# A change to a kernel

A Trainium2 kernel in raw Bass. Each change is traced through the code before it is run; then its result is given, and at the end why.

## The inputs

The reference program's inputs, by name, type and shape:

~~~text
r_dense_features: float32 [2048, 128]
ids: int32 [2048, 26]
tbl_0: float32 [12500, 128]
tbl_1: float32 [1000, 128]
tbl_2: float32 [12500, 128]
tbl_3: float32 [1000, 128]
tbl_4: float32 [125000, 128]
tbl_5: float32 [1000, 128]
tbl_6: float32 [1000, 128]
tbl_7: float32 [1000, 128]
tbl_8: float32 [1000, 128]
tbl_9: float32 [1000, 128]
tbl_10: float32 [12500, 128]
tbl_11: float32 [1000, 128]
tbl_12: float32 [12500, 128]
tbl_13: float32 [1000, 128]
tbl_14: float32 [12500, 128]
tbl_15: float32 [1250, 128]
tbl_16: float32 [1250, 128]
tbl_17: float32 [12500, 128]
tbl_18: float32 [1250, 128]
tbl_19: float32 [1000, 128]
tbl_20: float32 [12500, 128]
tbl_21: float32 [1000, 128]
tbl_22: float32 [12500, 128]
tbl_23: float32 [1250, 128]
tbl_24: float32 [12500, 128]
tbl_25: float32 [1000, 128]
W_top1: float32 [607, 512]
b_top1: float32 [512]
W_top2: float32 [512, 256]
b_top2: float32 [256]
W_top3: float32 [256, 1]
~~~

## The kernel

This version passes the check below. Parts that the changes do not touch are left out, as marked.

~~~python
from contextlib import ExitStack
import concourse.bass as bass
from concourse import mybir
F32 = mybir.dt.float32
F32R = mybir.dt.float32r
I32 = mybir.dt.int32
ALU = mybir.AluOpType
ACT = mybir.ActivationFunctionType
P = 128
QUAD = 32
PER = P // QUAD
TILES = 2
BANK = 512
NUM_TABLES = 26
SELECTED = [1, 3, 5, 6, 7, 8, 9, 11, 13, 19]
GATHERED = [f for f in range(NUM_TABLES) if f not in SELECTED]
def dlrm_kernel(nc: bass.Bass, dense, gathered_ids, selected_ids, tables, W1, b1, W2, b2, W3, out):
    B, D = dense.shape
    NT = len(tables)
    F = NT + 1
    H1, H2 = W1.shape[1], W2.shape[1]
    PAIRS = F * (F - 1) // 2
    MACRO = TILES * P
    NM = B // MACRO
    KC = next(k for k in range(1, 9) if PAIRS % k == 0 and PAIRS // k <= P)
    KP = PAIRS // KC
    N1, N2 = H1 // P, H2 // P
    GROUPS = MACRO // PER
    first_pair = [f * F - f * (f + 1) // 2 for f in range(F)]
    assert D == P and F <= QUAD and MACRO <= BANK and (N1, N2) == (4, 2)
    NS = len(SELECTED)
    NG = len(GATHERED)
    SROWS = tables[SELECTED[0]].shape[0]
    VC = 8
    VK = SROWS // VC
    assert all(tables[f].shape[0] == SROWS for f in SELECTED) and VK * VC == SROWS and VK <= P
    HALF = VC // 2
    HOTS = 2
    IDS = 5
    assert NS % IDS == 0 and NS % 2 == 0
    PARTS = ("hi", "lo")
    slots = list(range(1 + NG))
    groups = [slots[i:i + 4] for i in range(0, 1 + NG, 4)]
    NGR = len(groups)
    UNIT_BANKS = 2
    PER_BANK = 4
    UNIT = UNIT_BANKS * PER_BANK
    UNITS = P // PER // UNIT
    SW = PER * F
    EARLY = 2
    X_ORDER = ([("rows", 0, 2), ("table", 0), ("rows", 0, 3), ("table", 1), ("rows", 0, 4), ("table", 2),
# ... lines 52 to 54 left out
    X_USES = len(X_ORDER)
    assert X_USES % 2 == 0 and X_USES == 2 * NGR + NS and NGR == 5
    def is_last(m):
        return isinstance(m, int) and m == NM - 1
    def x_use(m, *step):
        if step[0] == "rows" and step[1] == 0 and step[2] < EARLY:
            return step[2] - EARLY
        return [use for use in X_ORDER if use[0] != "table" or not is_last(m)].index(step)
    def x_before(m, k, i=None):
        first = NS + EARLY + k
        return m * X_USES + first if i is None else m * (X_USES // 2) + (first + 1 - i) // 2
    def x_bank_of(k):
        return (NS + EARLY + k) % 2
    def start_use(j):
        return j - EARLY - NS
    def x_end(m, t):
        return x_use(m, "rows", t, NGR - 1) + 1
    assert F % 2 == 1 and 2 * GROUPS == P
    pair_banks = [list(range(f, min(f + 8, F - 1), 2)) for f in range(0, F - 1, 8)]
    Q_CHUNK = len(pair_banks)
    Q_H1 = Q_CHUNK + KC
    Q_H2 = Q_H1 + N1
    Q_Y = Q_H2 + N2
    T_USES = Q_Y + 1
    assert T_USES % 2 == 0
    def tail_at(m, q):
        if is_last(m):
            return q % 4, m * (T_USES // 2) + (q // 4 + 1) if q % 4 < 2 else q // 4
        return q % 2, m * (T_USES // 2) + (q // 2 + 1)
    GATHERS = TILES * NG
    TICKS = 2 * NS + 2 * TILES * UNITS + (KC - 1) + N1 + N2
    PACE_LEAD = 2
    with ExitStack() as ctx:
        def sb(name, shape, dt=F32):
            return ctx.enter_context(nc.sbuf_tensor(name, shape, dt))
        def ps(name, shape):
            return ctx.enter_context(nc.psum_tensor(name, shape, F32))
        def sem(name):
            return ctx.enter_context(nc.semaphore(name))
        with nc.sbuf_tensor("stage", [P, 2 * N1 * MACRO + 2 * KC * MACRO], F32) as stage:
            pass
        h1 = sb("h1", [P, 2, N1, MACRO], F32R)
        pairs_t = sb("pairs_t", [P, 2, KC, MACRO], F32R)
        ident = sb("ident", [P, P])
        ids_sb = sb("ids_sb", [P, B // P, NG], I32)
        rows = [sb(f"rows{t}", [P, 1 + NG, D]) for t in range(TILES)]
        x = sb("x", [D, MACRO, QUAD])
        dense_t = [sb(f"dense_t_{part}", [D, PER, GROUPS], F32R) for part in PARTS]
        gram = sb("gram", [P, F - 1, GROUPS])
        pairs = sb("pairs", [GROUPS, PER, PAIRS])
        w1d = [sb(f"w1d_{part}", [P, H1], F32R) for part in PARTS]
        w1p = [sb(f"w1p_{part}", [KP + 1, KC, H1], F32R) for part in PARTS]
        w2 = [sb(f"w2_{part}", [P, N1, H2], F32R) for part in PARTS]
        w3 = sb("w3", [P, N2])
        bias2 = sb("bias2", [P, N2])
        h2 = sb("h2", [P, N2, MACRO])
        y = sb("y", [GROUPS, NM, PER])
        table_hi = [sb(f"table_hi{j}", [VK, VC, D], F32R) for j in range(NS)]
        table_lo = [sb(f"table_lo{j}", [VK, VC, D], F32R) for j in range(NS)]
        picked = sb("picked", [D, NS, MACRO])
# ... lines 115 to 118 left out
        RAW = VC * D
        x1_flat = x[:, P:, :].rearrange("d b f -> d (b f)")
        h1_stage = stage[:, 0:2 * N1 * MACRO]
        raw_homes = ([x1_flat[0:VK, i * RAW:(i + 1) * RAW] for i in range(4)]
                     + [h1_stage[0:VK, i * RAW:(i + 1) * RAW] for i in range(2)])
        RAWS = len(raw_homes)
        table_raw = [home.rearrange("k (c d) -> k c d", c=VC) for home in raw_homes]
        raw_at = [0, 1, 2, 3, 4, 5, 0, 1, 2, 3]
        raw_use = [raw_at[:j].count(raw_at[j]) for j in range(NS)]
        assert len(raw_at) == NS and 4 * RAW <= P * QUAD and RAW == 2 * H1 == N1 * H2
        w1a_raw = h1_stage[:, 0:H1]
        w1b_raw = h1_stage[:, H1:2 * H1]
        w2_raw = h1_stage[:, RAW:2 * RAW].rearrange("p (c n) -> p c n", c=N1)
# ... lines 132 to 134 left out
        gram_ps = [ps(f"gram_ps{i}", [P, UNIT_BANKS, BANK]) for i in range(2)]
        tail_ps = [ps(f"tail_ps{i}", [P, BANK]) for i in range(2)]
        tail_banks = tail_ps + [b[:].rearrange("p a b -> p (a b)") for b in x_ps]
        ids_loaded = [sem("ids_loaded_first"), sem("ids_loaded_rest")]
        dense_loaded = [sem(f"dense_loaded{t}") for t in range(TILES)]
        weights_loaded = sem("weights_loaded")
        raw_loaded = [sem(f"raw_loaded{i}") for i in range(RAWS)]
        hi_ready = sem("hi_ready")
        lo_ready = sem("lo_ready")
        ids_all_loaded = [sem(f"ids_all_loaded{i}") for i in range(IDS)]
        iota_ready = sem("iota_ready")
        rows_ready = sem("rows_ready")
        ident_ready = sem("ident_ready")
        pads_ready = sem("pads_ready")
        ones_ready = sem("ones_ready")
        w_summed = sem("w_summed")
        w_hi_ready = [sem("w_hi_ready_act"), sem("w_hi_ready_dve")]
        w_lo_ready = sem("w_lo_ready")
        gathered = [[sem(f"gathered{t}_{g}") for g in range(NGR)] for t in range(TILES)]
        hot_ready = sem("hot_ready")
# ... lines 155 to 157 left out
        joined = [sem(f"joined{t}") for t in range(TILES)]
# ... lines 159 to 161 left out
        h1_hi_moved = sem("h1_hi_moved")
        h1_split = sem("h1_split")
        gram_filled = sem("gram_filled")
        gram_moved = [sem("gram_moved_act"), sem("gram_moved_dve")]
        tail_begun = sem("tail_begun")
        tail_filled = sem("tail_filled")
        paced = sem("paced")
        tail_moved = [sem(f"tail_moved{i}") for i in range(4)]
        stored = sem("stored")
        def x_slots(t, s0, s1):
            return x[:, t * P:(t + 1) * P, s0:s1]
        def wait_tail_moved(eng, m, q):
            i, n = tail_at(m, q)
            eng.wait_ge(tail_moved[i], n + 1)
        def wait(eng, s, value):
            if not isinstance(value, int) or value > 0:
                eng.wait_ge(s, value)
        block = ctx.enter_context(nc.Block())
        @block.sync
        def _(sp):
            def load_dense(m, t):
                sp.dma_start(rows[t][:, 0, :], dense[bass.ds((m * TILES + t) * P, P), :]).then_inc(dense_loaded[t], 16)
            def load_ids_all(m, j):
                src = selected_ids[j:j + 1, bass.ds(m * MACRO, MACRO)]
                sp.dma_start(ids_all[:, j % IDS:j % IDS + 1, :],
                             src.partition_broadcast(VK)).then_inc(ids_all_loaded[j % IDS], 16)
            def load_weights():
                sp.wait_ge(hi_ready, 5)
                sp.wait_ge(lo_ready, 5)
                sp.dma_start(w1a_raw, W1[0:D, :]).then_inc(weights_loaded, 16)
                sp.dma_start(w1b_raw, W1[D + PAIRS:, :]).then_inc(weights_loaded, 16)
                sp.dma_start(w1p_raw[0:KP], W1[D:D + PAIRS, :].rearrange("(c k) n -> k c n", k=KP)).then_inc(
                    weights_loaded, 16)
                sp.dma_start(w1p_raw[KP:KP + 1, 0, :], b1.rearrange("(a n) -> a n", a=1)).then_inc(weights_loaded, 16)
                sp.wait_ge(hi_ready, 6)
                sp.wait_ge(lo_ready, 6)
                sp.dma_start(w2_raw, W2.rearrange("(c p) n -> p c n", p=P)).then_inc(weights_loaded, 16)
                sp.dma_start(w3[:], W3.rearrange("(c p) o -> p (c o)", p=P),
                             allow_slow_non_contiguous=True).then_inc(weights_loaded, 16)
                sp.dma_start(bias2[:], b2.rearrange("(c p) -> p c", p=P),
                             allow_slow_non_contiguous=True).then_inc(weights_loaded, 16)
            def load_ids(t0, t1, loaded):
                src = gathered_ids[t0 * P:t1 * P, :].rearrange("(t p) f -> p t f", p=P)
                sp.dma_start(ids_sb[:, t0:t1, :], src).then_inc(loaded, 16)
            load_ids(0, TILES, ids_loaded[0])
            for j in range(NS):
                if j >= IDS:
                    sp.wait_ge(hot_ready, 2 * (j - IDS + 1))
                load_ids_all(0, j)
                if raw_use[j] > 0:
                    earlier = max(i for i in range(j) if raw_at[i] == raw_at[j])
                    sp.wait_ge(hi_ready, earlier + 1)
                    sp.wait_ge(lo_ready, earlier + 1)
                src = tables[SELECTED[j]].rearrange("(k c) d -> k c d", c=VC)
                sp.dma_start(table_raw[raw_at[j]], src).then_inc(raw_loaded[raw_at[j]], 16)
                if j == 3:
                    for t in range(TILES):
                        load_dense(0, t)
                if j == 5:
                    load_ids(TILES, B // P, ids_loaded[1])
            load_weights()
            def next_inputs(m):
                for j in range(IDS):
                    sp.wait_ge(hot_ready, (m - 1) * (2 * NS) + 2 * (j + IDS + 1))
                    load_ids_all(m, j)
                for t in range(TILES):
                    if t == 0:
                        sp.wait_ge(x_filled, x_before(m - 1, x_use(m - 1, "rows", 0, 0) + 1))
                    else:
                        sp.wait_ge(x_filled, x_before(m - 1, x_use(m - 1, "rows", 1, 0) + 1))
                    load_dense(m, t)
                for j in range(IDS, NS):
                    sp.wait_ge(hot_ready, m * (2 * NS) + 2 * (j - IDS + 1))
                    load_ids_all(m, j)
            with sp.Fori(1, NM) as m:
                next_inputs(m)
            i, n = tail_at(NM - 1, Q_Y)
            sp.wait_ge(tail_moved[i], n + 1)
            sp.dma_start(out.rearrange("(m g s) o -> g m (s o)", m=NM, s=PER), y[:]).then_inc(stored, 16)
            sp.wait_ge(stored, 16)
        @block.gpsimd
        def _(pool):
            def gather_group(m, t, g):
                if m > 0:
                    pool.wait_ge(x_filled, x_before(m - 1, x_use(m - 1, "rows", t, g) + 1))
                for slot in groups[g]:
                    if slot > 0:
                        number = t * NG + slot - 1
                        pace = (m - 1) * TICKS + number * TICKS // GATHERS - PACE_LEAD + 1
                        if m > 0 and pace > 0:
                            pool.wait_ge(paced, pace)
                        pool.indirect_dma_start(
                            out=rows[t][:, slot, :], out_offset=None, in_=tables[GATHERED[slot - 1]],
                            in_offset=bass.IndirectOffsetOnAxis(ap=ids_sb[:, m * TILES + t, slot - 1:slot], axis=0)
                        ).then_inc(gathered[t][g], 16)
            pool.iota(row_i[:], pattern=[[1, VC]], base=0, channel_multiplier=VC).then_inc(iota_ready, 1)
            pool.memset(ident[:], 0.0).then_inc(ident_ready, 1)
            pool.wait_ge(ident_ready, 1)
            pool.affine_select(out=ident[:], in_=ident[:], compare_op=ALU.not_equal, fill=1.0, base=0,
                               pattern=[[-1, P]], channel_multiplier=1).then_inc(ident_ready, 1)
            pool.wait_ge(ids_loaded[0], 16)
            for g in range(NGR):
                gather_group(0, 0, g)
            for g in range(NGR):
                pool.wait_ge(x_filled, 2 * g + 1)
                gather_group(0, 1, g)
            pool.wait_ge(ids_loaded[1], 16)
            for m in range(1, NM):
                for t in range(TILES):
                    for g in range(NGR):
                        gather_group(m, t, g)
        @block.tensor
        def _(pe):
            def x_bank(m, k):
                i = x_bank_of(k)
                wait(pe, x_moved[i], x_before(m, k, i))
                return x_ps[i]
            def transposes(m, t, g):
                pe.wait_ge(gathered[t][g], (m + 1) * 16 * sum(slot > 0 for slot in groups[g]))
                if g == 0:
                    pe.wait_ge(dense_loaded[t], (m + 1) * 16)
                bank = x_bank(m, x_use(m, "rows", t, g))
                for j, slot in enumerate(groups[g]):
                    last = pe.transpose(bank[:, j, :], rows[t][:, slot, :], ident[:])
                last.then_inc(x_filled, 1)
            def select(m, j):
# ... lines 288 to 294 left out
                for c in range(VC):
                    if c % HALF == 0:
                        pe.wait_ge(hot_ready, (m + 1) * (2 * NS) + (2 * j + c // HALF + 1))
                    v = hot[c // HALF][:, c % HALF, :]
                    first = pe.matmul(bank, table_hi[j][:, c, :], v, start=(c == 0), stop=False)
# ... lines 300 to 302 left out
                    if c == HALF - 1:
                        last.then_inc(hot_read, 1)
                last.then_inc(x_filled, 1)
            def gram_products(m, t, u):
                if u == 0:
                    if isinstance(m, int) and m == 0:
                        pe.wait_ge(pads_ready, t + 1)
                    for i in range(2):
                        pe.wait_ge(x_moved[i], x_before(m, x_end(m, t), i))
                    pe.wait_ge(joined[t], m + 1)
                k = t * UNITS + u
                for e in range(2):
                    wait(pe, gram_moved[e], m * (TILES * UNITS) + (k - 1))
                for i in range(UNIT):
                    a = t * P + PER * (u * UNIT + i)
                    last = pe.matmul(
                        gram_ps[k % 2][:, i // PER_BANK, (i % PER_BANK) * SW:(i % PER_BANK + 1) * SW],
                        x[:, a:a + PER, :], x[:, a:a + PER, 0:F], start=True, stop=True)
                    if i % PER_BANK == PER_BANK // 2:
                        last.then_inc(paced, 1)
                last.then_inc(gram_filled, 1)
            def tail_bank(m, q):
                i, n = tail_at(m, q)
                wait(pe, tail_moved[i], n)
                return tail_banks[i]
            def tail_ready(m, q):
                for earlier in range(max(0, q - (4 if is_last(m) else 2)), q):
                    wait_tail_moved(pe, m, earlier)
            def pair_transposes(m, q):
                if q == 0:
                    for e in range(2):
                        pe.wait_ge(gram_moved[e], (m + 1) * (TILES * UNITS))
                bank = tail_bank(m, q)
                for j, f in enumerate(pair_banks[q]):
                    last = pe.transpose(bank[:, j * P:(j + 1) * P],
                                        gram[:, f:f + 2, :].rearrange("p f g -> p (f g)"), ident[:])
                last.then_inc(tail_filled, 1)
            def chunk_transposes(m, c):
                tail_ready(m, sum(first_pair[fs[0]] < (c + 1) * KP for fs in pair_banks))
                bank = tail_bank(m, Q_CHUNK + c)
                pe.sem_inc(tail_begun, 1)
                for s in range(PER):
                    last = pe.transpose(bank[0:KP, s * GROUPS:(s + 1) * GROUPS],
                                        pairs[:, s, c * KP:(c + 1) * KP], ident[0:GROUPS, 0:GROUPS])
                    if c > 0 and s == 0:
                        last.then_inc(paced, 1)
                last.then_inc(tail_filled, 1)
            def add_product(bank, w, v, start=False, stop=False):
                pe.matmul(bank, w[0], v[0], start=start, stop=False)
                pe.matmul(bank, w[0], v[1], start=False, stop=False)
                return pe.matmul(bank, w[1], v[0], start=False, stop=stop)
            def layer1(m, n):
                bank = tail_bank(m, Q_H1 + n)[:, 0:MACRO]
                cols = slice(n * P, (n + 1) * P)
                pe.wait_ge(dense_kept, m + 1)
                add_product(bank, [w[:, cols] for w in w1d], [v[:].rearrange("p s g -> p (s g)") for v in dense_t],
                            start=True)
                for c in range(KC):
                    wait_tail_moved(pe, m, Q_CHUNK + c)
                    k = slice(0, KP + (c == 0))
                    last = add_product(bank, [w[k, c, cols] for w in w1p], [pairs_t[k, i, c, :] for i in range(2)],
                                       stop=(c == KC - 1))
                    if c == 0:
                        last.then_inc(paced, 1)
                last.then_inc(tail_filled, 1)
            def layer2(m, n):
                bank = tail_bank(m, Q_H2 + n)[:, 0:MACRO]
                cols = slice(n * P, (n + 1) * P)
                for c in range(N1):
                    wait_tail_moved(pe, m, Q_H1 + c)
                    last = add_product(bank, [w[:, c, cols] for w in w2], [h1[:, i, c, :] for i in range(2)],
                                       start=(c == 0), stop=(c == N1 - 1))
                    if c == 1:
                        last.then_inc(paced, 1)
                last.then_inc(tail_filled, 1)
            def layer3(m):
                tail_ready(m, Q_Y)
                bank = tail_bank(m, Q_Y)
                for s in range(PER):
                    for c in range(N2):
                        last = pe.matmul(bank[0:GROUPS, s:s + 1], h2[:, c, s * GROUPS:(s + 1) * GROUPS],
                                         w3[:, c:c + 1], start=(c == 0), stop=(c == N2 - 1))
                last.then_inc(tail_filled, 1)
            def macro_tile(m, before, ahead):
                transposes(m, 0, 2)
# ... lines 388 to 455 left out
            pe.sem_inc(paced, KC - 1 + N1 + N2)
            macro_tile(0, False, True)
            pe.wait_ge(w_lo_ready, 4)
            pe.wait_ge(ones_ready, 1)
            with pe.Fori(1, NM - 1) as m:
                macro_tile(m, True, True)
            macro_tile(NM - 1, True, False)
# ... lines 463 to 468 left out
            for n in range(N2):
                layer2(NM - 1, n)
            layer3(NM - 1)
        def gram_quadrants(copy, e, k):
            for s in (2 * e, 2 * e + 1):
                rows_s = slice(QUAD * s, QUAD * s + F)
                src = gram_ps[k % 2][rows_s, :, 0:PER_BANK * SW]
                src = src.rearrange("p b (i s f) -> p b i s f", s=PER, f=F)[:, :, :, s, 0:F - 1]
                dst = gram[rows_s, :, k * UNIT:(k + 1) * UNIT]
                last = copy(dst.rearrange("p f (b i) -> p b i f", b=UNIT_BANKS), src)
            return last
        def pair_columns(copy, m, q):
            for j, f0 in enumerate(pair_banks[q]):
                for i in range(2):
                    f = f0 + i
                    block_f = tail_banks[tail_at(m, q)[0]][i * GROUPS:(i + 1) * GROUPS, j * P:(j + 1) * P]
                    n = F - 1 - f
                    last = copy(pairs[:, :, first_pair[f]:first_pair[f] + n],
                                block_f.rearrange("p (s f) -> p s f", f=QUAD)[:, :, f + 1:F])
            return last
        @block.scalar
        def _(act):
            def copy(dst, src):
                return act.activation(dst, src, ACT.Copy)
            def transposes(m, t, g):
                k = x_use(m, "rows", t, g)
                bank = x_bank_of(k)
                act.wait_ge(x_filled, x_before(m, k + 1))
                if t == 0 and g == 0:
                    wait(act, dense_kept, m)
                n = len(groups[g])
                copy(x_slots(t, groups[g][0], groups[g][0] + n),
                     x_ps[bank][:, 0:n, :].rearrange("p f b -> p b f")).then_inc(x_moved[bank], 1)
            def pick(m, j):
                if isinstance(m, int) and m < 0:
                    m, k = 0, start_use(j)
                else:
                    if j == 0:
                        act.wait_ge(joined[1], m + 1)
                    k = x_use(m, "table", j)
                bank = x_bank_of(k)
                act.wait_ge(x_filled, x_before(m, k + 1))
                src = x_ps[bank][:].rearrange("p a b -> p (a b)")[:, 0:MACRO]
                copy(picked[:, j, :], src).then_inc(x_moved[bank], 1)
            def join(m, t):
                wait(act, gram_filled, (m - 1) * (TILES * UNITS) + (t + 1) * UNITS)
                if t == 0:
                    for i in range(2):
                        act.wait_ge(x_moved[i], x_before(m, -EARLY, i))
                copy(x_slots(t, 1 + NG, F),
                     picked[:, :, t * P:(t + 1) * P].rearrange("p f b -> p b f")).then_inc(joined[t], 1)
            def keep_dense(m):
                for i in range(2):
                    act.wait_ge(x_moved[i], x_before(m, x_end(m, 1), i))
                src = x[:, :, 0].rearrange("d (g s) -> d s g", s=PER)
                copy(dense_t[0][:], src).then_inc(dense_hi_kept, 1)
            def gram_products(m, t, u):
                k = t * UNITS + u
                act.wait_ge(gram_filled, m * (TILES * UNITS) + (k + 1))
                gram_quadrants(copy, 0, k).then_inc(gram_moved[0], 1)
            def pair_transposes(m, q):
                act.wait_ge(tail_filled, m * T_USES + (q + 1))
                pair_columns(copy, m, q).then_inc(tail_moved[tail_at(m, q)[0]], 1)
            def chunk_transposes(m, c):
                q = Q_CHUNK + c
                act.wait_ge(tail_filled, m * T_USES + (q + 1))
                copy(pairs_t[0:KP, 0, c, :], tail_banks[tail_at(m, q)[0]][0:KP, 0:MACRO]).then_inc(pairs_hi_moved, 1)
            def layer1(m, n):
                q = Q_H1 + n
                act.wait_ge(tail_filled, m * T_USES + (q + 1))
                act.activation(h1[:, 0, n, :], tail_banks[tail_at(m, q)[0]][:, 0:MACRO],
                               ACT.Relu).then_inc(h1_hi_moved, 1)
            def layer2(m, n):
                q = Q_H2 + n
                act.wait_ge(tail_filled, m * T_USES + (q + 1))
                bank = tail_at(m, q)[0]
                act.activation(h2[:, n, :], tail_banks[bank][:, 0:MACRO], ACT.Relu,
                               bias=bias2[:, n:n + 1]).then_inc(tail_moved[bank], 1)
            def layer3(m):
                act.wait_ge(tail_filled, m * T_USES + (Q_Y + 1))
                bank = tail_at(m, Q_Y)[0]
                copy(y[:, m, :], tail_banks[bank][0:GROUPS, 0:PER]).then_inc(tail_moved[bank], 1)
            def split_weights():
                act.wait_ge(weights_loaded, 16 * 7)
                copy(w1p[0][0:KP, 1:], w1p_raw[0:KP, 1:])
                copy(w1p[0][:, 0, :], w1p_raw[0:KP + 1, 0, :]).then_inc(w_hi_ready[0], 1)
                copy(w2[0][:], w2_raw).then_inc(w_hi_ready[0], 1)
            def macro_tile(m, before, ahead):
                transposes(m, 0, 2)
                if not before:
                    act.wait_ge(lo_ready, NS)
                join(m, 1)
                if ahead:
# ... lines 562 to 650 left out
        def _(dve):
            def copy(dst, src):
                return dve.tensor_copy(dst, src)
            def low_part(lo, whole, hi):
                return dve.tensor_tensor(lo, whole, hi.bitcast(F32), ALU.subtract)
            def build_hot(m, j):
                dve.wait_ge(ids_all_loaded[j % IDS], m * (16 * (NS // IDS)) + 16 * (j // IDS + 1))
                for h in range(2):
                    if h == 0:
                        wait(dve, hot_read, m * NS + j)
                    elif j > 0 and isinstance(m, int) and m == 0:
                        dve.wait_ge(x_filled, x_before(0, start_use(j - 1) + 1))
                    elif j > 0:
                        dve.wait_ge(x_filled, x_before(m - 1, x_use(m - 1, "table", j - 1) + 1))
                    elif isinstance(m, int) and m == 1:
                        dve.wait_ge(x_filled, x_before(0, start_use(NS - 1) + 1))
                    elif not (isinstance(m, int) and m == 0):
                        dve.wait_ge(x_filled, x_before(m - 2, x_use(m - 2, "table", NS - 1) + 1))
                    these = slice(h * HALF, (h + 1) * HALF)
                    dve.tensor_tensor(
                        hot[h][:], ids_all[:, j % IDS, :].unsqueeze(1).broadcast_to([VK, HALF, MACRO]),
                        row_f[0:VK, these].unsqueeze(2).broadcast_to([VK, HALF, MACRO]),
                        ALU.is_equal).then_inc(hot_ready, 1)
            def keep_dense(m):
                dve.wait_ge(dense_hi_kept, m + 1)
                src = x[:, :, 0].rearrange("d (g s) -> d s g", s=PER)
                low_part(dense_t[1][:], src, dense_t[0][:]).then_inc(dense_kept, 1)
            def gram_products(m, k):
                dve.wait_ge(gram_filled, m * (TILES * UNITS) + (k + 1))
                gram_quadrants(copy, 1, k).then_inc(gram_moved[1], 1)
            def pair_transposes(m, q):
                dve.wait_ge(tail_filled, m * T_USES + (q + 1))
                pair_columns(copy, m, q).then_inc(tail_moved[tail_at(m, q)[0]], 1)
            def chunk_transposes(m, c):
                q = Q_CHUNK + c
                dve.wait_ge(pairs_hi_moved, m * KC + (c + 1))
                bank = tail_at(m, q)[0]
                low_part(pairs_t[0:KP, 1, c, :], tail_banks[bank][0:KP, 0:MACRO],
                         pairs_t[0:KP, 0, c, :]).then_inc(tail_moved[bank], 1)
            def layer1(m, n):
                dve.wait_ge(h1_hi_moved, m * N1 + (n + 1))
                bank = tail_at(m, Q_H1 + n)[0]
                dve.scalar_tensor_tensor(h1[:, 1, n, :], tail_banks[bank][:, 0:MACRO], 0.0,
                                         h1[:, 0, n, :].bitcast(F32), ALU.max, ALU.subtract).then_inc(tail_moved[bank], 1)
            def macro_tile(m, before, ahead):
                if ahead:
                    build_hot(m + 1, 0)
                if before:
                    gram_products(m - 1, TILES * UNITS - 1)
                if ahead:
                    build_hot(m + 1, 1)
                if before:
                    pair_transposes(m - 1, 1)
                if ahead:
                    build_hot(m + 1, 2)
                if before:
                    pair_transposes(m - 1, 3)
                if ahead:
                    build_hot(m + 1, 3)
                if before:
                    chunk_transposes(m - 1, 0)
                    chunk_transposes(m - 1, 1)
                gram_products(m, 0)
                if before:
                    chunk_transposes(m - 1, 2)
                gram_products(m, 1)
                if before:
                    layer1(m - 1, 0)
                if ahead:
                    build_hot(m + 1, 4)
                gram_products(m, 2)
                if before:
                    layer1(m - 1, 1)
                if ahead:
                    build_hot(m + 1, 5)
                gram_products(m, 3)
                if before:
                    layer1(m - 1, 2)
                if ahead:
                    build_hot(m + 1, 6)
                if before:
                    layer1(m - 1, 3)
                else:
                    split_weights()
                keep_dense(m)
                if ahead:
                    build_hot(m + 1, 7)
                gram_products(m, UNITS)
                if ahead:
                    build_hot(m + 1, 8)
                gram_products(m, UNITS + 1)
                if ahead:
                    build_hot(m + 1, 9)
                gram_products(m, UNITS + 2)
            def split_weights():
                dve.wait_ge(lo_ready, NS)
                dve.memset(x[:, P:, F:], 0.0).then_inc(pads_ready, 1)
                dve.wait_ge(weights_loaded, 16 * 7)
                dve.tensor_tensor(w1a_raw, w1a_raw, w1b_raw, ALU.add).then_inc(w_summed, 1)
                dve.wait_ge(w_summed, 1)
                copy(w1d[0][:], w1a_raw).then_inc(w_hi_ready[1], 1)
                dve.wait_ge(w_hi_ready[0], 1)
                low_part(w1p[1][0:KP, 1:], w1p_raw[0:KP, 1:], w1p[0][0:KP, 1:]).then_inc(w_lo_ready, 1)
                low_part(w1p[1][:, 0, :], w1p_raw[0:KP + 1, 0, :], w1p[0][:, 0, :]).then_inc(w_lo_ready, 1)
                dve.wait_ge(w_hi_ready[0], 2)
                low_part(w2[1][:], w2_raw, w2[0][:]).then_inc(w_lo_ready, 1)
                dve.wait_ge(w_hi_ready[1], 1)
                low_part(w1d[1][:], w1a_raw, w1d[0][:]).then_inc(w_lo_ready, 1)
                dve.wait_ge(w_lo_ready, 2)
                dve.wait_ge(pads_ready, 2)
                copy(pairs_t[P - QUAD:, 1, 0, :], x[P - QUAD:, :, F])
                dve.tensor_scalar(pairs_t[P - QUAD:, 0, 0, :], x[P - QUAD:, :, F], 1.0, None,
                                  ALU.add).then_inc(ones_ready, 1)
                dve.wait_ge(ones_ready, 1)
            dve.nop().then_inc(tail_moved[1], 1)
            dve.memset(x[:, 0:P, F:], 0.0).then_inc(pads_ready, 1)
            dve.wait_ge(iota_ready, 1)
            copy(row_f[:], row_i[:]).then_inc(rows_ready, 1)
            dve.wait_ge(rows_ready, 1)
            def split_table(j):
                dve.wait_ge(hi_ready, j + 1)
                low_part(table_lo[j][:], table_raw[raw_at[j]], table_hi[j][:]).then_inc(lo_ready, 1)
            build_hot(0, 0)
            split_table(0)
# ... lines 775 to 788 left out
_INS = (["r_dense_features", "ids"] + [f"tbl_{f}" for f in range(NUM_TABLES)]
        + ["W_top1", "b_top1", "W_top2", "b_top2", "W_top3"])
def kernel(**inputs):
# ... lines 792 to 807 left out
    for name, a in given.items():
        arrays[f"in_{name}_dram"] = a
        aps[name] = nc.dram_tensor(f"in_{name}_dram", a.shape, _mybir.dt.from_np(a.dtype), kind="ExternalInput").ap()
    batch = inputs["r_dense_features"].shape[0]
    out = nc.dram_tensor("out_0_dram", (batch, 1), _mybir.dt.float32, kind="ExternalOutput").ap()
# ... lines 813 to 818 left out
~~~

## The check

Each version is built for the chip and then run in the instruction-level simulator with its race detector on. The run must end, and the outputs must be finite and agree with the reference within bounds. A version can fail by a data race, a semaphore race, a deadlock, NaN or inf, wrong values, a read of memory that it has not written, or a refusal by the build. The simulator fills memory that was never written with NaN and refuses most reads of bytes that still belong to an earlier tile.

## Change 1, to the kernel above

~~~diff
--- before.py
+++ after.py
@@ -27,7 +27,7 @@
     N1, N2 = H1 // P, H2 // P
     GROUPS = MACRO // PER
     first_pair = [f * F - f * (f + 1) // 2 for f in range(F)]
-    assert D == P and F <= QUAD and MACRO <= BANK and (N1, N2) == (4, 2)
+    assert D == P and F <= QUAD and 2 * F >= 2 * QUAD - 10 and MACRO <= BANK and (N1, N2) == (4, 2)
     NS = len(SELECTED)
     NG = len(GATHERED)
     SROWS = tables[SELECTED[0]].shape[0]
@@ -98,17 +98,19 @@
         ident = sb("ident", [P, P])
         ids_sb = sb("ids_sb", [P, B // P, NG], I32)
         rows = [sb(f"rows{t}", [P, 1 + NG, D]) for t in range(TILES)]
-        x = sb("x", [D, MACRO, QUAD])
+        x = sb("x", [D, MACRO, F])
         dense_t = [sb(f"dense_t_{part}", [D, PER, GROUPS], F32R) for part in PARTS]
-        gram = sb("gram", [P, F - 1, GROUPS])
-        pairs = sb("pairs", [GROUPS, PER, PAIRS])
+        gram = sb("gram", [SW, F - 1, GROUPS])
+        pairs_y = sb("pairs", [P, PER, PAIRS])
+        pairs = pairs_y[0:GROUPS]
+        y = pairs_y[GROUPS:GROUPS + 1, 0, 0:MACRO]
+        assert MACRO <= PAIRS
         w1d = [sb(f"w1d_{part}", [P, H1], F32R) for part in PARTS]
         w1p = [sb(f"w1p_{part}", [KP + 1, KC, H1], F32R) for part in PARTS]
         w2 = [sb(f"w2_{part}", [P, N1, H2], F32R) for part in PARTS]
         w3 = sb("w3", [P, N2])
         bias2 = sb("bias2", [P, N2])
         h2 = sb("h2", [P, N2, MACRO])
-        y = sb("y", [GROUPS, NM, PER])
         table_hi = [sb(f"table_hi{j}", [VK, VC, D], F32R) for j in range(NS)]
         table_lo = [sb(f"table_lo{j}", [VK, VC, D], F32R) for j in range(NS)]
         picked = sb("picked", [D, NS, MACRO])
@@ -119,13 +121,14 @@
         RAW = VC * D
         x1_flat = x[:, P:, :].rearrange("d b f -> d (b f)")
         h1_stage = stage[:, 0:2 * N1 * MACRO]
-        raw_homes = ([x1_flat[0:VK, i * RAW:(i + 1) * RAW] for i in range(4)]
-                     + [h1_stage[0:VK, i * RAW:(i + 1) * RAW] for i in range(2)])
+        raw_homes = ([x1_flat[0:VK, i * RAW:(i + 1) * RAW] for i in range(3)]
+                     + [stage[0:VK, i * RAW:(i + 1) * RAW] for i in range(3)]
+                     + [picked[0:VK].rearrange("d j b -> d (j b)")[:, NS * MACRO - RAW:]])
         RAWS = len(raw_homes)
         table_raw = [home.rearrange("k (c d) -> k c d", c=VC) for home in raw_homes]
-        raw_at = [0, 1, 2, 3, 4, 5, 0, 1, 2, 3]
+        raw_at = [0, 1, 2, 3, 4, 5, 6, 0, 1, 2]
         raw_use = [raw_at[:j].count(raw_at[j]) for j in range(NS)]
-        assert len(raw_at) == NS and 4 * RAW <= P * QUAD and RAW == 2 * H1 == N1 * H2
+        assert len(raw_at) == NS and 3 * RAW <= P * F and RAW == 2 * H1 == N1 * H2
         w1a_raw = h1_stage[:, 0:H1]
         w1b_raw = h1_stage[:, H1:2 * H1]
         w2_raw = h1_stage[:, RAW:2 * RAW].rearrange("p (c n) -> p c n", c=N1)
@@ -139,13 +142,13 @@
         dense_loaded = [sem(f"dense_loaded{t}") for t in range(TILES)]
         weights_loaded = sem("weights_loaded")
         raw_loaded = [sem(f"raw_loaded{i}") for i in range(RAWS)]
+        loads_begun = sem("loads_begun")
         hi_ready = sem("hi_ready")
         lo_ready = sem("lo_ready")
         ids_all_loaded = [sem(f"ids_all_loaded{i}") for i in range(IDS)]
         iota_ready = sem("iota_ready")
         rows_ready = sem("rows_ready")
         ident_ready = sem("ident_ready")
-        pads_ready = sem("pads_ready")
         ones_ready = sem("ones_ready")
         w_summed = sem("w_summed")
         w_hi_ready = [sem("w_hi_ready_act"), sem("w_hi_ready_dve")]
@@ -186,15 +189,13 @@
                 sp.dma_start(ids_all[:, j % IDS:j % IDS + 1, :],
                              src.partition_broadcast(VK)).then_inc(ids_all_loaded[j % IDS], 16)
             def load_weights():
-                sp.wait_ge(hi_ready, 5)
-                sp.wait_ge(lo_ready, 5)
+                sp.wait_ge(hi_ready, 6)
+                sp.wait_ge(lo_ready, 6)
                 sp.dma_start(w1a_raw, W1[0:D, :]).then_inc(weights_loaded, 16)
                 sp.dma_start(w1b_raw, W1[D + PAIRS:, :]).then_inc(weights_loaded, 16)
                 sp.dma_start(w1p_raw[0:KP], W1[D:D + PAIRS, :].rearrange("(c k) n -> k c n", k=KP)).then_inc(
                     weights_loaded, 16)
                 sp.dma_start(w1p_raw[KP:KP + 1, 0, :], b1.rearrange("(a n) -> a n", a=1)).then_inc(weights_loaded, 16)
-                sp.wait_ge(hi_ready, 6)
-                sp.wait_ge(lo_ready, 6)
                 sp.dma_start(w2_raw, W2.rearrange("(c p) n -> p c n", p=P)).then_inc(weights_loaded, 16)
                 sp.dma_start(w3[:], W3.rearrange("(c p) o -> p (c o)", p=P),
                              allow_slow_non_contiguous=True).then_inc(weights_loaded, 16)
@@ -203,22 +204,26 @@
             def load_ids(t0, t1, loaded):
                 src = gathered_ids[t0 * P:t1 * P, :].rearrange("(t p) f -> p t f", p=P)
                 sp.dma_start(ids_sb[:, t0:t1, :], src).then_inc(loaded, 16)
-            load_ids(0, TILES, ids_loaded[0])
-            for j in range(NS):
-                if j >= IDS:
-                    sp.wait_ge(hot_ready, 2 * (j - IDS + 1))
-                load_ids_all(0, j)
+            def load_table(j):
                 if raw_use[j] > 0:
-                    earlier = max(i for i in range(j) if raw_at[i] == raw_at[j])
-                    sp.wait_ge(hi_ready, earlier + 1)
-                    sp.wait_ge(lo_ready, earlier + 1)
+                    sp.wait_ge(hi_ready, raw_at.index(raw_at[j]) + 1)
+                    sp.wait_ge(lo_ready, raw_at.index(raw_at[j]) + 1)
                 src = tables[SELECTED[j]].rearrange("(k c) d -> k c d", c=VC)
                 sp.dma_start(table_raw[raw_at[j]], src).then_inc(raw_loaded[raw_at[j]], 16)
-                if j == 3:
-                    for t in range(TILES):
-                        load_dense(0, t)
-                if j == 5:
-                    load_ids(TILES, B // P, ids_loaded[1])
+            load_ids(0, TILES, ids_loaded[0])
+            for j in range(RAWS):
+                if j < IDS:
+                    load_ids_all(0, j)
+                load_table(j)
+            sp.sem_inc(loads_begun, 1)
+            for t in range(TILES):
+                load_dense(0, t)
+            load_ids(TILES, B // P, ids_loaded[1])
+            for j in range(IDS, NS):
+                if IDS < j <= IDS + NS - RAWS:
+                    load_table(RAWS + j - IDS - 1)
+                sp.wait_ge(hot_ready, 2 * (j - IDS + 1))
+                load_ids_all(0, j)
             load_weights()
             def next_inputs(m):
                 for j in range(IDS):
@@ -233,12 +238,16 @@
                 for j in range(IDS, NS):
                     sp.wait_ge(hot_ready, m * (2 * NS) + 2 * (j - IDS + 1))
                     load_ids_all(m, j)
-            with sp.Fori(1, NM) as m:
+            def store(m):
+                wait_tail_moved(sp, m, Q_Y)
+                sp.dma_start(out[bass.ds(m * MACRO, MACRO), :].rearrange("b o -> o b"), y).then_inc(stored, 16)
+            next_inputs(1)
+            with sp.Fori(2, NM) as m:
                 next_inputs(m)
-            i, n = tail_at(NM - 1, Q_Y)
-            sp.wait_ge(tail_moved[i], n + 1)
-            sp.dma_start(out.rearrange("(m g s) o -> g m (s o)", m=NM, s=PER), y[:]).then_inc(stored, 16)
-            sp.wait_ge(stored, 16)
+                store(m - 2)
+            store(NM - 2)
+            store(NM - 1)
+            sp.wait_ge(stored, 16 * NM)
         @block.gpsimd
         def _(pool):
             def gather_group(m, t, g):
@@ -260,6 +269,7 @@
             pool.affine_select(out=ident[:], in_=ident[:], compare_op=ALU.not_equal, fill=1.0, base=0,
                                pattern=[[-1, P]], channel_multiplier=1).then_inc(ident_ready, 1)
             pool.wait_ge(ids_loaded[0], 16)
+            pool.wait_ge(loads_begun, 1)
             for g in range(NGR):
                 gather_group(0, 0, g)
             for g in range(NGR):
@@ -305,19 +315,17 @@
                 last.then_inc(x_filled, 1)
             def gram_products(m, t, u):
                 if u == 0:
-                    if isinstance(m, int) and m == 0:
-                        pe.wait_ge(pads_ready, t + 1)
                     for i in range(2):
                         pe.wait_ge(x_moved[i], x_before(m, x_end(m, t), i))
                     pe.wait_ge(joined[t], m + 1)
                 k = t * UNITS + u
-                for e in range(2):
-                    wait(pe, gram_moved[e], m * (TILES * UNITS) + (k - 1))
+                wait(pe, gram_moved[k % 2], m * UNITS + k // 2)
                 for i in range(UNIT):
                     a = t * P + PER * (u * UNIT + i)
+                    v = x[:, a:a + PER, :].rearrange("d s f -> d (s f)")
                     last = pe.matmul(
-                        gram_ps[k % 2][:, i // PER_BANK, (i % PER_BANK) * SW:(i % PER_BANK + 1) * SW],
-                        x[:, a:a + PER, :], x[:, a:a + PER, 0:F], start=True, stop=True)
+                        gram_ps[k % 2][0:SW, i // PER_BANK, (i % PER_BANK) * SW:(i % PER_BANK + 1) * SW],
+                        v, v, start=True, stop=True)
                     if i % PER_BANK == PER_BANK // 2:
                         last.then_inc(paced, 1)
                 last.then_inc(gram_filled, 1)
@@ -331,11 +339,11 @@
             def pair_transposes(m, q):
                 if q == 0:
                     for e in range(2):
-                        pe.wait_ge(gram_moved[e], (m + 1) * (TILES * UNITS))
+                        pe.wait_ge(gram_moved[e], (m + 1) * UNITS)
                 bank = tail_bank(m, q)
                 for j, f in enumerate(pair_banks[q]):
-                    last = pe.transpose(bank[:, j * P:(j + 1) * P],
-                                        gram[:, f:f + 2, :].rearrange("p f g -> p (f g)"), ident[:])
+                    last = pe.transpose(bank[:, j * SW:(j + 1) * SW],
+                                        gram[:, f:f + 2, :].rearrange("p f g -> p (f g)"), ident[0:SW, 0:SW])
                 last.then_inc(tail_filled, 1)
             def chunk_transposes(m, c):
                 tail_ready(m, sum(first_pair[fs[0]] < (c + 1) * KP for fs in pair_banks))
@@ -378,10 +386,9 @@
             def layer3(m):
                 tail_ready(m, Q_Y)
                 bank = tail_bank(m, Q_Y)
-                for s in range(PER):
-                    for c in range(N2):
-                        last = pe.matmul(bank[0:GROUPS, s:s + 1], h2[:, c, s * GROUPS:(s + 1) * GROUPS],
-                                         w3[:, c:c + 1], start=(c == 0), stop=(c == N2 - 1))
+                for c in range(N2):
+                    last = pe.matmul(bank[0:1, 0:MACRO], w3[:, c:c + 1], h2[:, c, :],
+                                     start=(c == 0), stop=(c == N2 - 1))
                 last.then_inc(tail_filled, 1)
             def macro_tile(m, before, ahead):
                 transposes(m, 0, 2)
@@ -456,7 +463,7 @@
             pe.sem_inc(paced, KC - 1 + N1 + N2)
             macro_tile(0, False, True)
             pe.wait_ge(w_lo_ready, 4)
-            pe.wait_ge(ones_ready, 1)
+            pe.wait_ge(ones_ready, 4)
             with pe.Fori(1, NM - 1) as m:
                 macro_tile(m, True, True)
             macro_tile(NM - 1, True, False)
@@ -469,22 +476,22 @@
             for n in range(N2):
                 layer2(NM - 1, n)
             layer3(NM - 1)
-        def gram_quadrants(copy, e, k):
-            for s in (2 * e, 2 * e + 1):
-                rows_s = slice(QUAD * s, QUAD * s + F)
+        def gram_diagonal(copy, k):
+            for s in reversed(range(PER)):
+                rows_s = slice(s * F // 64 * 64, (s + 1) * F)
                 src = gram_ps[k % 2][rows_s, :, 0:PER_BANK * SW]
-                src = src.rearrange("p b (i s f) -> p b i s f", s=PER, f=F)[:, :, :, s, 0:F - 1]
+                src = src.rearrange("p b (i s f) -> p f s b i", s=PER, f=F)[:, 0:F - 1, s, :, :]
                 dst = gram[rows_s, :, k * UNIT:(k + 1) * UNIT]
-                last = copy(dst.rearrange("p f (b i) -> p b i f", b=UNIT_BANKS), src)
+                last = copy(dst.rearrange("p f (b i) -> p f b i", b=UNIT_BANKS), src)
             return last
         def pair_columns(copy, m, q):
             for j, f0 in enumerate(pair_banks[q]):
                 for i in range(2):
                     f = f0 + i
-                    block_f = tail_banks[tail_at(m, q)[0]][i * GROUPS:(i + 1) * GROUPS, j * P:(j + 1) * P]
+                    block_f = tail_banks[tail_at(m, q)[0]][i * GROUPS:(i + 1) * GROUPS, j * SW:(j + 1) * SW]
                     n = F - 1 - f
                     last = copy(pairs[:, :, first_pair[f]:first_pair[f] + n],
-                                block_f.rearrange("p (s f) -> p s f", f=QUAD)[:, :, f + 1:F])
+                                block_f.rearrange("p (s f) -> p s f", f=F)[:, :, f + 1:F])
             return last
         @block.scalar
         def _(act):
@@ -501,6 +508,8 @@
                      x_ps[bank][:, 0:n, :].rearrange("p f b -> p b f")).then_inc(x_moved[bank], 1)
             def pick(m, j):
                 if isinstance(m, int) and m < 0:
+                    if j == NS - RAW // MACRO:
+                        act.wait_ge(lo_ready, RAWS)
                     m, k = 0, start_use(j)
                 else:
                     if j == 0:
@@ -515,8 +524,8 @@
                 if t == 0:
                     for i in range(2):
                         act.wait_ge(x_moved[i], x_before(m, -EARLY, i))
-                copy(x_slots(t, 1 + NG, F),
-                     picked[:, :, t * P:(t + 1) * P].rearrange("p f b -> p b f")).then_inc(joined[t], 1)
+                copy(x_slots(t, 1 + NG, F).rearrange("d b f -> d f b"),
+                     picked[:, :, t * P:(t + 1) * P]).then_inc(joined[t], 1)
             def keep_dense(m):
                 for i in range(2):
                     act.wait_ge(x_moved[i], x_before(m, x_end(m, 1), i))
@@ -524,8 +533,9 @@
                 copy(dense_t[0][:], src).then_inc(dense_hi_kept, 1)
             def gram_products(m, t, u):
                 k = t * UNITS + u
-                act.wait_ge(gram_filled, m * (TILES * UNITS) + (k + 1))
-                gram_quadrants(copy, 0, k).then_inc(gram_moved[0], 1)
+                if k % 2 == 0 or isinstance(m, int) and m == 0 and t == 0:
+                    act.wait_ge(gram_filled, m * (TILES * UNITS) + (k + 1))
+                    gram_diagonal(copy, k).then_inc(gram_moved[k % 2], 1)
             def pair_transposes(m, q):
                 act.wait_ge(tail_filled, m * T_USES + (q + 1))
                 pair_columns(copy, m, q).then_inc(tail_moved[tail_at(m, q)[0]], 1)
@@ -547,7 +557,9 @@
             def layer3(m):
                 act.wait_ge(tail_filled, m * T_USES + (Q_Y + 1))
                 bank = tail_at(m, Q_Y)[0]
-                copy(y[:, m, :], tail_banks[bank][0:GROUPS, 0:PER]).then_inc(tail_moved[bank], 1)
+                wait(act, stored, 16 * m)
+                copy(y.rearrange("p (g s) -> p s g", s=PER),
+                     tail_banks[bank][0:1, 0:MACRO].rearrange("p (s g) -> p s g", s=PER)).then_inc(tail_moved[bank], 1)
             def split_weights():
                 act.wait_ge(weights_loaded, 16 * 7)
                 copy(w1p[0][0:KP, 1:], w1p_raw[0:KP, 1:])
@@ -677,7 +689,7 @@
                 low_part(dense_t[1][:], src, dense_t[0][:]).then_inc(dense_kept, 1)
             def gram_products(m, k):
                 dve.wait_ge(gram_filled, m * (TILES * UNITS) + (k + 1))
-                gram_quadrants(copy, 1, k).then_inc(gram_moved[1], 1)
+                gram_diagonal(copy, k).then_inc(gram_moved[1], 1)
             def pair_transposes(m, q):
                 dve.wait_ge(tail_filled, m * T_USES + (q + 1))
                 pair_columns(copy, m, q).then_inc(tail_moved[tail_at(m, q)[0]], 1)
@@ -710,21 +722,18 @@
                 if before:
                     chunk_transposes(m - 1, 0)
                     chunk_transposes(m - 1, 1)
-                gram_products(m, 0)
                 if before:
                     chunk_transposes(m - 1, 2)
-                gram_products(m, 1)
-                if before:
+                    gram_products(m, 1)
                     layer1(m - 1, 0)
                 if ahead:
                     build_hot(m + 1, 4)
-                gram_products(m, 2)
                 if before:
                     layer1(m - 1, 1)
                 if ahead:
                     build_hot(m + 1, 5)
-                gram_products(m, 3)
-                if before:
+                if before:
+                    gram_products(m, 3)
                     layer1(m - 1, 2)
                 if ahead:
                     build_hot(m + 1, 6)
@@ -735,16 +744,12 @@
                 keep_dense(m)
                 if ahead:
                     build_hot(m + 1, 7)
-                gram_products(m, UNITS)
                 if ahead:
                     build_hot(m + 1, 8)
                 gram_products(m, UNITS + 1)
                 if ahead:
                     build_hot(m + 1, 9)
-                gram_products(m, UNITS + 2)
             def split_weights():
-                dve.wait_ge(lo_ready, NS)
-                dve.memset(x[:, P:, F:], 0.0).then_inc(pads_ready, 1)
                 dve.wait_ge(weights_loaded, 16 * 7)
                 dve.tensor_tensor(w1a_raw, w1a_raw, w1b_raw, ALU.add).then_inc(w_summed, 1)
                 dve.wait_ge(w_summed, 1)
@@ -757,13 +762,12 @@
                 dve.wait_ge(w_hi_ready[1], 1)
                 low_part(w1d[1][:], w1a_raw, w1d[0][:]).then_inc(w_lo_ready, 1)
                 dve.wait_ge(w_lo_ready, 2)
-                dve.wait_ge(pads_ready, 2)
-                copy(pairs_t[P - QUAD:, 1, 0, :], x[P - QUAD:, :, F])
-                dve.tensor_scalar(pairs_t[P - QUAD:, 0, 0, :], x[P - QUAD:, :, F], 1.0, None,
-                                  ALU.add).then_inc(ones_ready, 1)
-                dve.wait_ge(ones_ready, 1)
+                for i in range(2):
+                    copy(pairs_t[P - QUAD:, i, 0, :], h2[P - QUAD:, i, :]).then_inc(ones_ready, 1)
+                dve.wait_ge(ones_ready, 4)
             dve.nop().then_inc(tail_moved[1], 1)
-            dve.memset(x[:, 0:P, F:], 0.0).then_inc(pads_ready, 1)
+            for i in range(2):
+                dve.memset(h2[P - QUAD:, i, :], 1.0 - i).then_inc(ones_ready, 1)
             dve.wait_ge(iota_ready, 1)
             copy(row_f[:], row_i[:]).then_inc(rows_ready, 1)
             dve.wait_ge(rows_ready, 1)
~~~

### Trace

1. Hunks in order.
- Assert: `2 * F >= 2 * QUAD - 10`.
- Buffers: `x` has F columns, `gram` has SW rows, and `pairs_y` holds `pairs` and a one-row `y`.
- Raw table homes: three in `x`, three in `stage`, one in `picked`; `raw_at` is new.
- Semaphores: `loads_begun` added, `pads_ready` removed.
- SP: new load order, and a store per macro tile.
- Pool: waits on `loads_begun`.
- PE: dense gram operand, parity waits on `gram_moved`, 108-wide pair transposes, `layer3` transposed, `ones_ready` 4.
- `gram_diagonal` replaces `gram_quadrants`; `pair_columns` uses SW and F.
- ACT: wait in `pick`, reordered `join`, parity in `gram_products`, `y` write after `stored`.
- DVE: `gram_products` calls thinned, pad memset gone, ones built from `h2`.
Partly left out: kernel, macro_tile, select.

2. Sizes. F=27, PER=4, SW=108, PAIRS=351, KC=3, KP=117, MACRO=256, UNITS=4, RAW=1024, NS=10. The assert gives 54 >= 54 and holds. `3 * RAW <= P * F` is 3072 <= 3456. `MACRO <= PAIRS` is 256 <= 351. `x` shrinks by 256*5*4 = 5120 bytes per partition, `pairs_y` costs what `pairs` did, and the old `y` goes. Net semaphores: one more raw home, plus `loads_begun`, minus `pads_ready`, so one more. No space concern.

3. Do raw homes collide? Tables 0..2 sit in x1, 3..5 at stage 0..3071, 6 in `picked` columns 1536..2559, and 7..9 reuse homes 0..2. `load_table(7)` waits `hi_ready` and `lo_ready` at 1, table 8 at 2, table 9 at 3: the earlier tenant's number plus one. The weights go over stage, whose last table is 5; both waits are 6. The definition of `w1p_raw` is left out, but inside stage the 6/6 waits cover it. Closed for the printed lines.

4. `picked` as a home: slots 6..9 are overwritten by `pick(-1, 6)` onward. `if j == NS - RAW // MACRO` is j=6, and it waits `lo_ready` 7, which follows `split_table(6)`, itself behind `hi_ready` 7. Could this wait deadlock ACT? Pick 6 already needs the product of table 6, which uses `table_lo[6]`, so the same split is needed anyway. Picks 0..5 touch columns below 1536.

5. x1 homes against ACT writes: `act.wait_ge(lo_ready, NS)` stands before `join(m, 1)` in macro tile 0, so all ten tables are split before x1 is filled by it. The rest of that body is left out and unchanged.

6. SP start. Tables 0..6 have `raw_use` 0, so no wait precedes `loads_begun`; the Pool wait is met. Then j=5 waits `hot_ready` 2; j=6 loads table 7, then waits 4; j=7 table 8, wait 6; j=8 table 9, wait 8; j=9 waits 10. Each ids slot j%5 is refilled after both halves of hot j-5. The split waits concern tables 0..2 only, and ids 5 is already issued before the first. No cycle appears.

7. Gram operand. `v` is [128, 108], output [108, 108]; four fill 432 of 512 columns. Every column of `v` is written by transposes (slots 0..16) and join (17..26), so the removed pads are no longer read. PE still waits `x_moved` and `joined`.

8. `gram_diagonal` rows: s=3 starts at 81//64*64=64, giving 64:108; s=2 gives 0:81; s=1 gives 0:54; s=0 gives 0:27. In reversed order rows 81..107 keep s=3, 54..80 s=2, 27..53 s=1, 0..26 s=0. Values are right provided the writes land in order. Start partitions 0 and 64 are quadrant starts. Source and destination both iterate f (26), b (2), i (4). Every source row below 108 is written by the matmuls.

9. Are those overlapping writes on one engine a race? They are write after write, with no wait. The Trainium skill's PSUM page states that ScalarE and VectorE queues are strict FIFO, and the vector page states that the next DVE operation does not start until the pipe empties, though it warns this is no fence for a same-engine read after write. None of the four copies reads `gram`; their source is PSUM. The order of the writes is thus supported, while how strictly the detector treats such a pair remains a residual risk. The semaphore is on the last copy, s=0.

10. Parity counts. PE before k waits `gram_moved[k % 2]` >= 4m + k//2. m=0: k=2 and k=3 wait 1, k=5 waits 2, k=7 waits 3; m=1, k=0 waits 4. That is exactly the evacuation of k-2. In macro tile 0 ACT moves k=0..3, giving `gram_moved[1]` 1 and 2; DVE moves k=5 to make 3. Could the two engines' increments mix? PE fills k=5 only after value 2, and DVE waits `gram_filled` 6, so they are ordered. Pair transposes wait 4(m+1) on each, and four per parity occur. DVE takes k=7 of the previous tile, then 1, 3, 5, in their former places, so no new cycle arises there. Apart from k=1 and k=3 of macro tile 0, which ACT moves and which the waits just traced order before DVE's k=5, the two engines read different `gram_ps` tensors, so no bank is shared.

11. Pair transposes: [108, 128] against `ident[0:SW, 0:SW]` gives [128, 108]; 4*108=432 columns. `pair_columns` splits 108 as s=4, f=27. Consistent.

12. Ones row. DVE memsets `h2[96:, 0]` to 1 and `h2[96:, 1]` to 0 (`ones_ready` 2), then copies them to `pairs_t` (4). Is the read ordered after the memset, now that the `pads_ready` wait is gone? `dve.wait_ge(w_lo_ready, 2)` waits for later completions on the same in-order engine, with `rows_ready` in between. Row 117 of part 0 is 1, of part 1 is 0. PE waits `ones_ready` 4 before tile 1, so ACT's later writes of `h2` and `pairs_t`, behind `tail_filled`, follow.

13. `layer3`: `w3[:, c:c+1]` stationary, `h2[:, c, :]` moving, output [1, 256], start at c=0, stop at c=1. ACT maps (s g) to (g s), and batch b = 4g+s as in `dense_t`. The write goes to partition 64, outside `pairs` rows 0..63. `out` slice as [1, 256] is contiguous.

14. Stores. `layer3(m)` waits `stored` 16m, and `store(m)` waits `tail_moved` for Q_Y=13: bank 1, n+1 = 7m+8, or 7m+5 for the last tile. The loop m=2..NM-1 stores 0..NM-3, then NM-2 and NM-1; final wait 16*NM. Only one store is in flight. Does ACT ever wait on a store SP cannot reach? `layer3(m-1)` in tile m needs `store(m-2)`, issued after `next_inputs(m)`, whose waits end in tile m-1. Peeling `next_inputs(1)` keeps the order. No cycle.

15. Weighing: no certain fault was met. The riskiest new access is the overlapping `gram` write in `gram_diagonal`, closed by `reversed(range(PER))` on an in-order engine; next is `picked` as a raw home, closed by `act.wait_ge(lo_ready, RAWS)`. The forecast is a pass, with a data race as the leftover doubt.

Verdict before the run: it passes the check (chance of passing: 81 in 100).

### Result

The version failed with a data race.

~~~text
RaceCondition: Single-core race (core 0)
WRITE(gram) without proper synchronization with prior op WRITE(gram) which is Activation instruction #31, but this WRITE is only synchronized with Activation instructions through #29.
Prior Instruction I-2958 : ACT Activation wait:S[gram_filled]>=1 out=[dt.float32@gram_set+106496:[[1664, 44], [64, 26], [1, 8]]] in=[dt.float32@gram_ps0_set+65617:[[1024, 44], [1, 26], [512, 2], [108, 4]], 0, 1, 0] func=ActivationFunctionType.Copy 
Current Instruction I-2959 : ACT Activation out=[dt.float32@gram_set:[[1664, 81], [64, 26], [1, 8]]] in=[dt.float32@gram_ps0_set+54:[[1024, 81], [1, 26], [512, 2], [108, 4]], 0, 1, 0] func=ActivationFunctionType.Copy 
~~~

## Trying a fix

Step 9 of the trace already held this doubt. I-2958 is the s=3 copy into `gram` rows 64 to 107, I-2959 the s=2 copy into rows 0 to 80; rows 64 to 80 meet. `reversed(range(PER))` brings no wait. A repair must order all four copies on both engines.

~~~diff
--- before.py
+++ after.py
@@ -167,4 +167,5 @@
         gram_filled = sem("gram_filled")
         gram_moved = [sem("gram_moved_act"), sem("gram_moved_dve")]
+        gram_laid = [sem(f"gram_laid{i}") for i in range(2)]
         tail_begun = sem("tail_begun")
         tail_filled = sem("tail_filled")
@@ -477,5 +478,5 @@
                 layer2(NM - 1, n)
             layer3(NM - 1)
-        def gram_diagonal(copy, k):
+        def gram_diagonal(eng, copy, m, k):
             for s in reversed(range(PER)):
                 rows_s = slice(s * F // 64 * 64, (s + 1) * F)
@@ -484,4 +485,7 @@
                 dst = gram[rows_s, :, k * UNIT:(k + 1) * UNIT]
                 last = copy(dst.rearrange("p f (b i) -> p f b i", b=UNIT_BANKS), src)
+                if s > 0:
+                    last.then_inc(gram_laid[k % 2], 1)
+                    eng.wait_ge(gram_laid[k % 2], m * (UNITS * (PER - 1)) + (k // 2 * (PER - 1) + PER - s))
             return last
         def pair_columns(copy, m, q):
@@ -536,5 +540,5 @@
                 if k % 2 == 0 or isinstance(m, int) and m == 0 and t == 0:
                     act.wait_ge(gram_filled, m * (TILES * UNITS) + (k + 1))
-                    gram_diagonal(copy, k).then_inc(gram_moved[k % 2], 1)
+                    gram_diagonal(act, copy, m, k).then_inc(gram_moved[k % 2], 1)
             def pair_transposes(m, q):
                 act.wait_ge(tail_filled, m * T_USES + (q + 1))
@@ -690,5 +694,5 @@
             def gram_products(m, k):
                 dve.wait_ge(gram_filled, m * (TILES * UNITS) + (k + 1))
-                gram_diagonal(copy, k).then_inc(gram_moved[1], 1)
+                gram_diagonal(dve, copy, m, k).then_inc(gram_moved[1], 1)
             def pair_transposes(m, q):
                 dve.wait_ge(tail_filled, m * T_USES + (q + 1))
~~~

Each overlapping copy now waits for its predecessor's completion. Each diagonal adds 3 to its parity's semaphore, 12 per macro tile, matching the waits. At the handover of odd diagonals, ACT leaves 6 and DVE's first wait is for 7, after `gram_moved[1]` and `gram_filled` have ordered the two. The waits are met by the same engine's earlier copies, so no cycle arises. The main risk is a second fault hidden behind this early stop, perhaps in the new stores or raw homes. Chance of passing: 78 in 100.

The patched version passed the check.

The run confirms that waits between the overlapping copies satisfy the check and that no further fault stops it; the patched version was not run on a chip. The patch cures the fault and keeps the whole change. The forecast's "met by the same engine's earlier copies" is incomplete: DVE's first wait, for 7, also counts ACT's 6 increments.

## Why change 1 failed

By the message, a write on ACT over an earlier ACT write's bytes needs synchronization covering that write. Before the change, `slice(QUAD * s, QUAD * s + F)` made the four places disjoint.

Neither run shows harm on a chip. The Trainium skill's PSUM page gives ScalarE and VectorE strict FIFO queues, but its ScalarE page says that back-to-back ACTIVATEs overlap by about 93 ns, so the start of the next copy does not by itself prove that the earlier write has landed.

The trace in hindsight. Step 9 went wrong. It asked the right question about the right lines, then answered "The order of the writes is thus supported" and left only "a residual risk". A FIFO queue orders issue; that the earlier write has landed was assumed.

It also used the VectorE pipeline flush, although the first such copies are on ACT. The Trainium skill's VectorE page calls that flush a start-to-start gap, not a visibility fence.

Step 8 had already listed all four row ranges. Beside them, the single `.then_inc` after `gram_diagonal` showed that no wait could separate the copies. The code elsewhere waits on its own engine, as in `dve.wait_ge(w_summed, 1)`.

Step 15 repeated the error by calling the overlap "closed by `reversed(range(PER))`", which sets program order only; the patched version adds the completion waits. The recounts in steps 2, 10 and 14 hold.

To carry over. When a later instruction on ACT or DVE writes bytes that an earlier one on the same engine wrote, look for a wait or an explicit drain before it that covers the earlier write's completion; this detector does not accept program order on ACT in its place.
